# A change to a kernel

A Trainium2 kernel in raw Bass. Each change is traced through the code before it is run; then its result is given, and at the end why.

## The kernel

This version passes the check below. Parts that the changes do not touch are left out, as marked.

~~~python
from contextlib import ExitStack
import concourse.bass as bass
from concourse import mybir
ALU = mybir.AluOpType
ACT = mybir.ActivationFunctionType
AX_X = mybir.AxisListType.X
F32 = mybir.dt.float32
F32R = mybir.dt.float32r
I32 = mybir.dt.int32
P = 128
Q = 32
NEG = -1e30
EPS = 1e-5
def build(nc, x, itok, cond_w, cond_b, cond_v, gamma, beta, fc1_q, fc1_s, fc1_b, fc2_q, fc2_s, fc2_b, out):
    B, S, D = x.shape
    F = fc1_q.shape[1]
    NJ = S // P
    ND = D // P
    NF = F // P
    NG = NF // ND
# ... lines 21 to 27 stand in the diff
            return ctx.enter_context(nc.sbuf_tensor(name, shape, dt))
        def sem(name):
            return ctx.enter_context(nc.semaphore(name))
        with ExitStack() as raw:
            q1, s1, q2, s2 = (raw.enter_context(nc.sbuf_tensor(name, shape, dt)) for name, shape, dt in (
                ("fc1_codes", [P, ND, F], I32), ("fc1_scaled", [P, ND, F], F32),
                ("fc2_codes", [P, NF, D], I32), ("fc2_scaled", [P, NF, D], F32)))
        w1_hi = sb("w1_hi", [P, ND, F], F32R)
        w1_lo = sb("w1_lo", [P, ND, F], F32R)
        w2_hi = sb("w2_hi", [P, NF, D], F32R)
        w2_lo = sb("w2_lo", [P, NF, D], F32R)
        wc_hi = sb("wc_hi", [P, ND, P], F32R)
        wc_lo = sb("wc_lo", [P, ND, P], F32R)
        hT_hi = sb("hT_hi", [P, ND, S], F32R)
        hT_lo = sb("hT_lo", [P, ND, S], F32R)
        xt = [sb(f"x{p}", [P, NJ, D]) for p in range(2)]
        scratch = sb("scratch", [P, NJ * SLOT])
        xs_hi = [sb(f"xs_hi{i}", [P, D], F32R) for i in range(2)]
        xs_lo = [sb(f"xs_lo{i}", [P, D], F32R) for i in range(2)]
        with ExitStack() as shared:
            h_f = [shared.enter_context(nc.sbuf_tensor(f"h_f{i}", [P, S], F32)) for i in range(2)]
        part_hi = sb("part_hi", [P, S], F32R)
        part_lo = sb("part_lo", [P, S], F32R)
        coef = sb("coef", [P, S], F32R)
        u_rows = sb("u_rows", [P, D], F32R)
        u_sums = sb("u_sums", [P, Q])
        e_all = sb("e_all", [P, NJ, Q])
        y_f = [sb(f"y_f{i}", [P, S]) for i in range(2)]
        y_hi = [sb(f"y_hi{i}", [P, S], F32R) for i in range(2)]
        y_lo = [sb(f"y_lo{i}", [P, S], F32R) for i in range(2)]
        b2h = sb("b2h", [P, D])
        ident = sb("ident", [P, P])
        v_bc = sb("v_bc", [P, P])
        sgn = sb("sgn", [P, P])
        ident_q = sb("ident_q", [P, Q])
        row_kind = sb("row_kind", [P, 4])
        sgn_blk = sb("sgn_blk", [P, NJ])
        pen_sel = sb("pen_sel", [P, NJ])
        pen_own = sb("pen_own", [P, NJ])
        ones = sb("ones", [P, Q])
        b1c = sb("b1c", [P, 1])
        v_col = sb("v_col", [P, 1])
        gam = sb("gam", [P, ND])
        bet = sb("bet", [P, ND])
        b1 = sb("b1", [P, NF])
        tok_i = sb("tok_i", [P, B], I32)
        tok = sb("tok", [P, B])
        is0 = sb("is0", [P, B])
        is1 = sb("is1", [P, B])
# ... lines 77 to 82 stand in the diff
        par = sb("par", [P, B, 8])
        cur = sb("cur", [P, 8])
        pen_p = sb("pen_p", [P, P])
        columns4 = sb("columns4", [P, 12 * NJ])
        taken = iter(range(12))
        def small():
            k = next(taken)
            return columns4[:, k * NJ:(k + 1) * NJ]
        pen_c = small()
        blk_max = small()
        s_col = small()
# ... lines 94 to 96 left out
        dcnt = small()
        c_row = small()
        stats = sb("stats", [P, NJ, 6])
        mv = sb("mv", [P, NJ, 2])
        ve = small()
        nt = small()
        rs_i = small()
        rstd = [small() for _ in range(2)]
        th = scratch[:, 0:S]
        sc_row = scratch[:, SLOT:SLOT + S]
        fwd = scratch[:, 2 * SLOT:2 * SLOT + S + 1]
# ... lines 108 to 115 stand in the diff
            return ap.rearrange("p (j n) -> p j n", j=NJ)
        def f32(ap):
            return ap.bitcast(F32)
        def bank(name):
            return ctx.enter_context(nc.psum_tensor(name, [P, 512], F32))
# ... lines 121 to 126 stand in the diff
        bias_in = sem("bias_in")
        x_in = [[sem(f"x_in{p}_{J}") for J in range(NJ)] for p in range(2)]
        stored = [sem(f"stored{J}") for J in range(NJ)]
        pool_const = sem("pool_const")
        dve_const = sem("dve_const")
# ... lines 132 to 138 stand in the diff
        xt_ready = sem("xt_ready")
        at_done = sem("at_done")
        tanh_done = sem("tanh_done")
        sc_mm = sem("sc_mm")
        sc_ready = sem("sc_ready")
        args_ready = sem("args_ready")
        exp_done = sem("exp_done")
        pc_ready = sem("pc_ready")
        xs_ready = sem("xs_ready")
        xs_used = sem("xs_used")
        usum_done = sem("usum_done")
# ... lines 150 to 159 left out
        h_ready = sem("h_ready")
# ... lines 161 to 169 left out
        final_done = sem("final_done")
        last_rows = sem("last_rows")
        LAST = 2 * NF - 4
        PE_PLAN = {3: [("T", 0)], 4: [("AT", 0), ("T", 1)], 5: [("AT", 1), ("T", 2)], 6: [("AT", 2), ("T", 3)],
                   7: [("AT", 3)], 8: [("SC", 0)], 14: [("USUM", 0), ("U", 0)], 16: [("DSUM", 0)],
                   18: [("PZ", 0)], 19: [("PZ", 1)], 20: [("PZ", 2)], 21: [("PZ", 3)]}
        ACT_PLAN = {3: [("XT", 0)], 4: [("XT", 1)], 5: [("XT", 2)], 6: [("XT", 3)], 7: [("TANH", 0)],
                    8: [("SC", 0)], 12: [("EXP", 0)], 14: [("U", 0)], 18: [("PZ", 0)], 19: [("PZ", 1)],
                    20: [("PZ", 2)], 21: [("PZ", 3)]}
        DVE_PLAN = {3: [("XT", 0)], 4: [("XT", 1)], 5: [("XT", 2)], 6: [("XT", 3)], 7: [("PAR", 0)],
                    8: [("SCAN", 0)], 9: [("COLS", 0)], 10: [("ROWMAX", 0)], 11: [("ARGS", 0)], 12: [("XS", 0)],
# ... lines 181 to 199 stand in the diff
            return isinstance(b, int) and b == B - 1
# ... lines 201 to 223 stand in the diff
            x_dram = x.rearrange("b (j p) d -> (b j) p d", p=P)
            out_dram = out.rearrange("b (j p) d -> (b j) p d", p=P)
            def load_x(a, p):
                for J in range(NJ):
                    sp.dma_start(xt[p][:, J, :], x_dram[bass.ds(a * NJ + J, 1), :, :].rearrange("a p d -> p (a d)")).then_inc(x_in[p][J], 16)
# ... lines 229 to 251 stand in the diff
                for J in range(NJ):
                    sp.wait_ge(stored[J], b * 16)
                    sp.dma_start(xt[p][:, J, :], x_dram[bass.ds((b + 1) * NJ + J, 1), :, :].rearrange("a p d -> p (a d)")).then_inc(x_in[p][J], 16)
            with sp.Fori(0, B // 2 - 1) as i:
                turn(i * 2 + 1, 0)
                turn(i * 2 + 2, 1)
            for b in (B - 2, B - 1):
                for J in range(NJ):
                    store(b, b % 2, J)
            for J in range(NJ):
                sp.wait_ge(stored[J], 16 * B)
        @block.gpsimd
        def _(pool):
            done = [0]
            def link(ins):
# ... lines 267 to 310 stand in the diff
                stage_a(i * 2 + 2, 0)
# ... lines 312 to 328 stand in the diff
                act.wait_ge(sc_mm, a + 1)
                copy(sc_row, a_ps[0][:]).then_inc(sc_ready, 1)
            def exps(a, _):
                act.wait_ge(args_ready, a + 1)
                nc.scalar.activation(e_all[:, :, 0:3], e_arg[:].rearrange("p (j o) -> p j o", o=1).to_broadcast([P, NJ, 3]),
                                     ACT.Exp).then_inc(exp_done, 1)
                nc.scalar.activation(c_f, c_f, ACT.Exp, bias=m_col[:, 0:1]).then_inc(exp_done, 1)
                for J in range(NJ):
                    blk = p_f[:, J * P:(J + 1) * P]
                    nc.scalar.activation(blk, blk, ACT.Exp, bias=s_col[:, J:J + 1]).then_inc(exp_done, 1)
            def u_hi_part(a, _):
                act.wait_ge(u_done, a + 1)
                copy(u_rows[:], a_ps[0][:]).then_inc(u_hi, 1)
            def pool_rows(a, J):
                if J == 0:
                    act.wait_ge(c_ready, a + 1)
                act.wait_ge(pz_done, a * NJ + (J + 1))
                nc.scalar.activation(pooled[J], a_ps[J % 2][:], ACT.Copy, scale=c_row[:, J:J + 1]).then_inc(pooled_done, 1)
            def h_scaled(a, c):
                act.wait_ge(h_tr, a * ND + (c + 1))
                if c >= 2:
                    act.wait_ge(hT_done, a * ND + (c - 1))
                nc.scalar.activation(h_f[c % 2][:], a_ps[c % 2][:], ACT.Identity, bias=bet[:, c:c + 1],
                                     scale=gam[:, c:c + 1]).then_inc(h_affine, 1)
            steps = {"XT": xt_hi_part, "TANH": tanh, "SC": scores, "EXP": exps, "U": u_hi_part, "PZ": pool_rows}
            def silu(b, k):
                act.wait_ge(fc1_done, b * NF + (k + 1))
# ... lines 356 to 365 stand in the diff
                nc.scalar.activation(hi, wf, ACT.Copy, scale=1.0 if g < ND else 0.5).then_inc(w_unit[g], 1)
# ... lines 367 to 379 stand in the diff
                            steps[name](b + 1, n)
                if with_a:
# ... lines 382 to 391 stand in the diff
            for c in range(ND):
                h_scaled(0, c)
            ffn(0, True, True)
            ffn(1, True)
            with act.Fori(1, B // 2 - 1) as i:
                ffn(i * 2, True)
                ffn(i * 2 + 1, True)
            ffn(B - 2, True)
            ffn(B - 1, False)
        @block.vector
        def _(dve):
            v = nc.vector
            done = [0]
            def link(ins):
                done[0] += 1
                ins.then_inc(dve_const, 1)
# ... lines 408 to 444 stand in the diff
                def count(self, ins):
                    self.n += 1
                    ins.then_inc(dve_step, 1)
                def wait(self):
                    dve.wait_ge(dve_step, self.base + self.n)
                def __call__(self, ins):
                    self.count(ins)
                    self.wait()
# ... lines 453 to 462 stand in the diff
                v.tensor_tensor(lo, xt[p][:, n, :], f32(hi), ALU.subtract).then_inc(xs_ready, 1)
            def params(a, _, p, ch):
                flat = par[:].rearrange("p b k -> p (b k)")
                ch(v.tensor_copy(cur[:], flat[:, bass.ds(a * 8, 8)]))
                ch(v.tensor_scalar(pen_p[:], sgn[:], cur[:, 0:1], NEG, ALU.is_equal, ALU.mult))
                ch(v.tensor_scalar(pen_c[:], sgn_blk[:], cur[:, 0:1], NEG, ALU.is_equal, ALU.mult))
                ch(v.tensor_tensor(pen_c[:], pen_c[:], pen_own[:], ALU.min))
            def scans(a, _, p, ch):
                dve.wait_ge(sc_ready, a + 1)
                ch(v.memset(fwd[:, 0:1], NEG))
                ch(v.memset(bwd[:, S:S + 1], NEG))
                ch(v.tensor_tensor_scan(fwd[:, 1:S + 1], sc_row, sc_row, NEG, ALU.max, ALU.max))
                ch(v.tensor_tensor_scan(bwd[:, 0:S][:, ::-1], sc_row[:, ::-1], sc_row[:, ::-1], NEG, ALU.max, ALU.max))
            def columns(a, _, p, ch):
                ch(v.tensor_reduce(blk_max[:], by_block(sc_row), AX_X, ALU.max))
                ch(v.tensor_tensor(by_block(th), by_block(sc_row), ident[:].rearrange("p (o n) -> p o n", o=1).to_broadcast([P, NJ, P]), ALU.mult))
                ch(v.tensor_reduce(s_col[:], by_block(th), AX_X, ALU.add))
                ch(v.tensor_tensor(e_arg[:], s_col[:], blk_max[:], ALU.subtract))
                ch(v.tensor_tensor(m_sel[:], blk_max[:], pen_sel[:], ALU.add))
                ch(v.tensor_reduce(m_col[:], m_sel[:], AX_X, ALU.max))
            def row_max(a, _, p, ch):
                ch(v.tensor_tensor(th, fwd[:, 0:S], bwd[:, 1:S + 1], ALU.max))
                ch(v.tensor_scalar(sc_row, fwd[:, 1:S + 1], cur[:, 1:2], None, ALU.add))
                ch(v.scalar_tensor_tensor(sc_row, bwd[:, 0:S], cur[:, 2:3], sc_row, ALU.add, ALU.max))
                ch(v.scalar_tensor_tensor(sc_row, th, cur[:, 3:4], sc_row, ALU.add, ALU.max))
            def exp_args(a, _, p, ch):
                ch(v.tensor_tensor(by_block(p_f), pen_p[:].rearrange("p (o n) -> p o n", o=1).to_broadcast([P, NJ, P]), by_block(sc_row), ALU.subtract))
                v.tensor_tensor(by_block(c_f), pen_c[:].rearrange("p (n o) -> p n o", o=1).to_broadcast([P, NJ, P]), by_block(sc_row),
                                ALU.subtract).then_inc(args_ready, 1)
            def split_pc(a, _, p, ch):
                dve.wait_ge(exp_done, a * 6 + 6)
                ch(v.tensor_copy(part_hi[:], p_f))
                ch(v.tensor_tensor(part_lo[:], p_f, f32(part_hi[:]), ALU.subtract))
                ch(v.tensor_copy(coef[:], c_f))
                v.scalar_tensor_tensor(coef[:], f32(coef[:]), row_kind[:, 1:2], c_f, ALU.mult, ALU.add).then_inc(pc_ready, 1)
            def move_usum(a, _, p, ch):
                dve.wait_ge(usum_done, a + 1)
                v.tensor_scalar(u_sums[:], a_ps[1][:, 0:1].to_broadcast([P, Q]), row_kind[:, 3:4], None, ALU.mult).then_inc(usum_ready, 1)
            def row_scale(a, _, p, ch):
                dve.wait_ge(dsum_done, a + 1)
                ch(v.tensor_tensor(by_block(th[:, 0:P]), by_block(a_ps[1][:, 0:P]),
                                   ident_q[:].rearrange("p (o n) -> p o n", o=1).to_broadcast([P, NJ, Q]), ALU.mult))
                ch(v.tensor_reduce(dcnt[:], by_block(th[:, 0:P]), AX_X, ALU.add))
                ch(v.tensor_tensor(dcnt[:], dcnt[:], cur[:, 4:4 + NJ], ALU.mult))
                v.reciprocal(c_row[:], dcnt[:]).then_inc(c_ready, 1)
            def split_u(a, _, p, ch):
                dve.wait_ge(u_hi, a + 1)
                v.scalar_tensor_tensor(u_rows[:], f32(u_rows[:]), row_kind[:, 2:3], a_ps[0][:], ALU.mult, ALU.add).then_inc(u_ready, 1)
# ... lines 511 to 513 left out
            def row_rstd(a, _, p, ch):
# ... lines 515 to 518 left out
                ch(v.tensor_tensor(ve[:], mv[:, :, 1], ve[:], ALU.add))
                ch(v.tensor_scalar(rs_i[:].bitcast(I32), ve[:].bitcast(I32), 1, None, ALU.logical_shift_right))
                ch(v.tensor_scalar(rstd[0][:].bitcast(I32), rs_i[:].bitcast(I32), -1.0, float(0x5f3759df), ALU.mult, ALU.add))
                for n in range(3):
                    y, new = rstd[n % 2], rstd[(n + 1) % 2]
                    ch(v.tensor_tensor(nt[:], y[:], y[:], ALU.mult))
                    ch(v.scalar_tensor_tensor(nt[:], nt[:], -0.5, ve[:], ALU.mult, ALU.mult))
                    ch(v.scalar_tensor_tensor(new[:], nt[:], 1.5, y[:], ALU.add, ALU.mult))
            def normalise(a, _, p, ch):
                for J in range(NJ):
                    dve.wait_ge(res_added, a * NJ + (J + 1))
                    v.tensor_scalar(pooled[J], pooled[J], mv[:, J, 0:1], rstd[1][:, J:J + 1], ALU.subtract,
                                    ALU.mult).then_inc(h_ready, 1)
            def split_h(a, c):
                dve.wait_ge(h_affine, a * ND + (c + 1))
                if c == 0 and not is_first(a):
                    dve.wait_ge(fc1_done, a * NF)
                f = h_f[c % 2][:]
                v.tensor_copy(hT_hi[:, c, :], f).then_inc(hT_hi_done, 1)
                dve.wait_ge(hT_hi_done, a * ND + (c + 1))
                v.tensor_tensor(hT_lo[:, c, :], f, f32(hT_hi[:, c, :]), ALU.subtract).then_inc(hT_done, 1)
            steps = {"XT": xt_lo_part, "PAR": params, "SCAN": scans, "COLS": columns, "ROWMAX": row_max,
                     "ARGS": exp_args, "PC": split_pc, "USUM": move_usum, "DSUM": row_scale,
                     "XS": split_x, "U": split_u, "LN": row_stats, "RSTD": row_rstd, "H": normalise}
            def dequantise(g):
# ... lines 544 to 549 stand in the diff
                    dve.wait_ge(fc2_done, b * NF + (k - 1))
                v.tensor_copy(y_hi[k % 2][:], y_f[k % 2][:]).then_inc(yhi_done, 1)
                dve.wait_ge(yhi_done, b * NF + (k + 1))
                v.tensor_tensor(y_lo[k % 2][:], y_f[k % 2][:], f32(y_hi[k % 2][:]), ALU.subtract).then_inc(split_done, 1)
            def finish(b, p):
                if not is_last(b):
                    dve.wait_ge(fc2_done, b * NF + NF)
                for r in range(NJ):
                    if is_last(b):
                        dve.wait_ge(last_rows, r + 1)
                    dve.wait_ge(bias_added, b * NJ + (r + 1))
                    v.tensor_tensor(xt[p][:, r, :], z_ps[r][:], xt[p][:, r, :], ALU.add).then_inc(final_done, 1)
# ... lines 562 to 569 stand in the diff
                    if first:
                        for name, g in DVE_LATE.get(h, []):
# ... lines 572 to 578 stand in the diff
                if with_a:
                    assert ch.n == A_STEPS, ch.n
                    for c in range(ND):
                        split_h(b + 1, c)
# ... lines 583 to 593 stand in the diff
            ffn(0, 0, True, True)
            ffn(1, 1, True)
            with dve.Fori(1, B // 2 - 1) as i:
                ffn(i * 2, 0, True)
                ffn(i * 2 + 1, 1, True)
            ffn(B - 2, 0, True)
            ffn(B - 1, 1, False)
        @block.tensor
        def _(pe):
            mm = nc.tensor.matmul
            def transpose_x(a, s, p):
# ... lines 605 to 625 stand in the diff
            def quadrant(q):
                return slice(q * Q, (q + 1) * Q), dict(tile_position=(0, q * Q))
            def u_sum(a, _, p):
                pe.wait_ge(exp_done, a * 6 + 1)
                for L in range(NJ):
                    rows, place = quadrant(L)
                    last = mm(a_ps[0][rows, :], e_all[:, L, :], xt[p][:, L, :], start=True, stop=True, **place)
                last.then_inc(u_done, 1)
            def e_sums(a, _, p):
                pe.wait_ge(exp_done, a * 6 + 1)
                for L in range(NJ):
                    rows, place = quadrant(L)
                    last = mm(a_ps[1][rows, 0:2], e_all[:, L, :], ones[:, 0:2], start=True, stop=True, **place)
                last.then_inc(usum_done, 1)
            def p_sums(a, _, p):
                pe.wait_ge(exp_done, a * 6 + 6)
                pe.wait_ge(usum_ready, a + 1)
                for n, (left, right) in enumerate(((ones, p_f), (u_sums, c_f))):
                    for q in range(P // Q):
                        rows, place = quadrant(q)
                        last = mm(by_block(a_ps[1][rows, 0:P]), left[:], by_block(right)[:, :, rows],
                                  start=(n == 0), stop=(n == 1), **place)
                last.then_inc(dsum_done, 1)
            def pool_block(a, J, p):
                o, cols = a_ps[J % 2][:], slice(J * P, (J + 1) * P)
# ... lines 651 to 653 left out
                elif J == 1:
# ... lines 655 to 658 left out
                hi, lo = xs_buffers(a, J)
                mm(o, part_hi[:, cols], hi, start=True, stop=False)
                mm(o, part_hi[:, cols], lo, start=False, stop=False)
                mm(o, part_lo[:, cols], hi, start=False, stop=False).then_inc(xs_used, 1)
                mm(o, coef[:, cols], u_rows[:], start=False, stop=True).then_inc(pz_done, 1)
            def transpose_h(a, c):
                if c == 0:
                    pe.wait_ge(h_ready, a * NJ + NJ)
                if c >= 2:
                    pe.wait_ge(h_affine, a * ND + (c - 1))
                for J in range(NJ):
                    last = nc.tensor.transpose(a_ps[c % 2][:, J * P:(J + 1) * P], pooled[J][:, c * P:(c + 1) * P], ident[:])
                last.then_inc(h_tr, 1)
            steps = {"T": transpose_x, "AT": project, "SC": scores, "U": u_sum, "USUM": e_sums, "DSUM": p_sums,
                     "PZ": pool_block}
# ... lines 674 to 685 stand in the diff
                last.then_inc(fc1_done, 1)
            def fc2(b, k):
                if is_first(b) and k % NG == 0:
                    pe.wait_ge(w_unit[ND + k // NG], 3)
                pe.wait_ge(split_done, b * NF + (k + 1))
                if k == 0 and not is_first(b):
                    pe.wait_ge(final_done, b * NJ)
                for r in range(NJ):
                    rows = slice(r * P, (r + 1) * P)
                    mm(z_ps[r][:], y_hi[k % 2][:, rows], w2_hi[:, k, :], start=(k == 0), stop=False)
                    mm(z_ps[r][:], y_hi[k % 2][:, rows], w2_lo[:, k, :], start=False, stop=False)
                    last = mm(z_ps[r][:], y_lo[k % 2][:, rows], w2_hi[:, k, :], start=False, stop=(k == NF - 1))
                    if is_last(b) and k == NF - 1:
                        last.then_inc(last_rows, 1)
                if not (is_last(b) and k == NF - 1):
                    last.then_inc(fc2_done, 1)
            def ffn(b, p, with_a):
                for h in range(LAST):
# ... lines 704 to 707 left out
                    if with_a:
                        for name, n in PE_PLAN.get(h, []):
                            steps[name](b + 1, n, 1 - p)
                if with_a:
                    transpose_h(b + 1, 0)
                    transpose_h(b + 1, 1)
                fc2(b, NF - 2)
                if with_a:
                    transpose_h(b + 1, 2)
                    transpose_h(b + 1, 3)
                fc2(b, NF - 1)
# ... lines 719 to 725 stand in the diff
                transpose_h(0, c)
            fc1(0, 0)
            fc1(0, 1)
            ffn(0, 0, True)
            ffn(1, 1, True)
            with pe.Fori(1, B // 2 - 1) as i:
                ffn(i * 2, 0, True)
                ffn(i * 2 + 1, 1, True)
            ffn(B - 2, 0, True)
            ffn(B - 1, 1, False)
# ... lines 736 to 738 left out
def kernel(**inputs):
# ... lines 740 to 745 left out
    for name in _INS:
        a = _np.ascontiguousarray(inputs[name])
        arrays[f"in_{name}_dram"] = a
        args.append(nc.dram_tensor(f"in_{name}_dram", a.shape, _mybir.dt.from_np(a.dtype), kind="ExternalInput").ap())
    shape = arrays["in_x_dram"].shape
    args.append(nc.dram_tensor("out_0_dram", shape, _mybir.dt.float32, kind="ExternalOutput").ap())
# ... lines 752 to 754 left out
~~~

## The check

Each version is built for the chip and then run in the instruction-level simulator with its race detector on. The run must end, and the outputs must be finite and agree with the reference within bounds. A version can fail by a data race, a semaphore race, a deadlock, NaN or inf, wrong values, a read of memory that it has not written, or a refusal by the build. The simulator fills memory that was never written with NaN and refuses most reads of bytes that still belong to an earlier tile.

## Change 1, to the kernel above

~~~diff
--- before.py
+++ after.py
@@ -21,7 +21,7 @@
     assert tuple(cond_w.shape) == (D, P)
     assert S == 512 and D == 512 and NJ == 4 and ND == 4 and NF == 16 and B % 2 == 0
     SLOT = 514
-    POOL_CONSTS = 15
+    POOL_CONSTS = 7
     A_STEPS = 50
     with ExitStack() as ctx:
         def sb(name, shape, dt=F32):
@@ -77,6 +77,8 @@
         row_i = sb("row_i", [P, NJ], I32)
         blk_i = sb("blk_i", [P, NJ], I32)
         blk_d = sb("blk_d", [P, NJ])
+        part_i = sb("part_i", [P, 2], I32)
+        part_f = sb("part_f", [P, 2])
         row_f = sb("row_f", [P, NJ])
         row_a = sb("row_a", [P, NJ])
         row_b = sb("row_b", [P, NJ])
@@ -108,8 +110,6 @@
         bwd = scratch[:, 3 * SLOT:3 * SLOT + S + 1]
         p_f = scratch[:, 2 * SLOT:2 * SLOT + S]
         c_f = scratch[:, 3 * SLOT:3 * SLOT + S]
-        kinds = scratch[:, 0:4 * P].rearrange("p (k n) -> p k n", k=4)
-        kinds_d = scratch[:, 2 * SLOT:2 * SLOT + 4 * P].rearrange("p (k n) -> p k n", k=4)
         pooled = [scratch[:, J * SLOT:J * SLOT + D] for J in range(NJ)]
         wc_f = scratch[:, SLOT:SLOT + ND * P]
         def by_block(ap):
@@ -121,6 +121,7 @@
         z_ps = [bank(f"z_ps{r}") for r in range(NJ)]
         y_ps = [bank(f"y_ps{i}") for i in range(2)]
         a_ps = [bank(f"a_ps{i}") for i in range(2)]
+        wc_in = sem("wc_in")
         cond_in = sem("cond_in")
         const_in = sem("const_in")
         tok_in = sem("tok_in")
@@ -132,7 +133,6 @@
         dve_step = sem("dve_step")
         cond_ready = sem("cond_ready")
         w_in = [sem(f"w_in{g}") for g in range(2 * ND)]
-        codes_f = sem("codes_f")
         w_unit = [sem(f"w_unit{g}") for g in range(2 * ND)]
         xt_tr = sem("xt_tr")
         xt_hi = sem("xt_hi")
@@ -181,19 +181,17 @@
                     13: [("PC", 0)], 14: [("USUM", 0)], 15: [("U", 0), ("XS", 1)], 16: [("DSUM", 0)],
                     18: [("LN", 0), ("XS", 2)], 19: [("LN", 1), ("XS", 3)], 20: [("LN", 2)], 21: [("LN", 3)],
                     22: [("RSTD", 0)], 23: [("H", 0)]}
-        PE_FIRST = [("T", 0), ("T", 1), ("AT", 0), ("T", 2), ("AT", 1), ("T", 3), ("AT", 2), ("AT", 3), ("SC", 0),
-                    ("USUM", 0), ("U", 0), ("DSUM", 0),
+        PE_FIRST = [("AT", 0), ("AT", 1), ("AT", 2), ("AT", 3), ("SC", 0), ("USUM", 0), ("U", 0), ("DSUM", 0),
                     ("PZ", 0), ("PZ", 1), ("PZ", 2), ("PZ", 3)]
-        ACT_FIRST = [("XT", 0), ("XT", 1), ("XT", 2), ("XT", 3), ("TANH", 0), ("C", 0), ("SC", 0), ("C", 1), ("H", 0),
-                     ("C", 2), ("EXP", 0), ("H", 1), ("U", 0), ("C", 3), ("H", 2), ("PZ", 0), ("PZ", 1),
-                     ("PZ", 2), ("PZ", 3), ("H", 3), ("C", 4)]
-        DVE_FIRST = [("XT", 0), ("XT", 1), ("KINDS", 0), ("XT", 2), ("XT", 3), ("PAR", 0), ("XS", 0),
-                     ("SCAN", 0), ("COLS", 0), ("ROWMAX", 0), ("ARGS", 0), ("XS", 1), ("USUM", 0), ("PC", 0),
-                     ("U", 0), ("XS", 2), ("XS", 3), ("DSUM", 0), ("L", 0), ("L", 1), ("LN", 0), ("LN", 1), ("LN", 2), ("LN", 3),
-                     ("RSTD", 0), ("H", 0), ("L", 2)]
-        POOL_FIRST = [0, 1, 2, 3]
-        DVE_LATE = {0: [("D", 5)], 1: [("D", 6)], 2: [("L", 5)], 7: [("L", 6)], 13: [("D", 7)], 20: [("L", 7)]}
-        ACT_LATE = {0: [("H", 5)], 2: [("H", 6)], 15: [("H", 7)]}
+        ACT_FIRST = [("XT", 0), ("XT", 1), ("XT", 2), ("XT", 3), ("TANH", 0), ("SC", 0), ("W", 0), ("EXP", 0), ("U", 0),
+                     ("PZ", 0), ("PZ", 1), ("PZ", 2), ("W", ND), ("PZ", 3)]
+        DVE_FIRST = [("XT", 0), ("XT", 1), ("XT", 2), ("XT", 3), ("PAR", 0), ("D", 0), ("SCAN", 0), ("COLS", 0),
+                     ("ROWMAX", 0), ("ARGS", 0), ("XS", 0), ("XS", 1), ("USUM", 0), ("PC", 0), ("U", 0), ("DSUM", 0),
+                     ("XS", 2), ("XS", 3), ("L", 0), ("LN", 0), ("D", ND), ("LN", 1), ("LN", 2), ("LN", 3),
+                     ("RSTD", 0), ("H", 0), ("L", ND)]
+        DVE_LATE = {0: [("D", 1)], 1: [("D", 5)], 2: [("L", 1)], 3: [("D", 2), ("L", 5)], 4: [("D", 6)], 5: [("L", 2)],
+                    6: [("L", 6)], 15: [("D", 3)], 16: [("D", 7)], 17: [("L", 3)], 19: [("L", 7)]}
+        ACT_LATE = {1: [1], 2: [5], 4: [2], 5: [6], 16: [3], 17: [7]}
         def is_first(a):
             return isinstance(a, int) and a == 0
         def is_last(b):
@@ -201,23 +199,15 @@
         def xs_buffers(a, n):
             return (hT_hi[:, n, :], hT_lo[:, n, :]) if is_first(a) else (xs_hi[n % 2][:], xs_lo[n % 2][:])
         def xt_buffers(a, s):
-            if is_first(a) and s % 2:
-                return y_ps[0], y_hi[0], y_lo[0]
-            return a_ps[0], part_hi, part_lo
-        def xt_behind(a):
-            return 2 if is_first(a) else 1
+            if is_first(a):
+                return z_ps[s][:], hT_hi[:, s, :], hT_lo[:, s, :]
+            return a_ps[0][:], part_hi[:], part_lo[:]
         def w_views(g):
+            part = slice((g % ND) * NG, (g % ND + 1) * NG)
             if g < ND:
-                return q1[:, g, :], s1[:, g, :], w1_hi[:, g, :], w1_lo[:, g, :]
-            rows = slice((g - ND) * NG, (g - ND + 1) * NG)
-            return tuple(t[:, rows, :].rearrange("p k d -> p (k d)") for t in (q2, s2, w2_hi, w2_lo))
-        def w_lo_part(engine, e, g):
-            _, wf, hi, lo = w_views(g)
-            e.wait_ge(w_unit[g], 2)
-            if g < ND:
-                engine.tensor_tensor(lo, wf, f32(hi), ALU.subtract).then_inc(w_unit[g], 1)
-            else:
-                engine.scalar_tensor_tensor(lo, wf, 0.5, f32(hi), ALU.mult, ALU.subtract).then_inc(w_unit[g], 1)
+                cols = slice(part.start * P, part.stop * P)
+                return tuple(t[:, :, cols] for t in (q1, s1, w1_hi, w1_lo))
+            return tuple(t[:, part, :] for t in (q2, s2, w2_hi, w2_lo))
         block = ctx.enter_context(nc.Block())
         @block.sync
         def _(sp):
@@ -229,23 +219,27 @@
             def store(b, p, J):
                 sp.wait_ge(final_done, b * NJ + (J + 1))
                 sp.dma_start(out_dram[bass.ds(b * NJ + J, 1), :, :].rearrange("a p d -> p (a d)"), xt[p][:, J, :]).then_inc(stored[J], 16)
-            sp.dma_start(tok_i[:], itok.rearrange("(o d) -> o d", o=1).to_broadcast([P, B])).then_inc(tok_in, 16)
-            sp.dma_start(wc_f.rearrange("p (c a) -> p c a", c=ND), cond_w.rearrange("(c p) a -> p c a", p=P)).then_inc(cond_in, 16)
+            def load_w1(g):
+                cols = slice(g * NG * P, (g + 1) * NG * P)
+                sp.dma_start(q1[:, :, cols], fc1_q[:, cols].rearrange("(c p) f -> p c f", p=P)).then_inc(w_in[g], 16)
+                sp.dma_start(s1[:, :, cols], fc1_s[:, cols].rearrange("(o k) f -> o k f", o=1).to_broadcast([P, ND, NG * P])).then_inc(w_in[g], 16)
+            def load_w2(g):
+                rows = slice(g * NG, (g + 1) * NG)
+                sp.dma_start(q2[:, rows, :], fc2_q[g * NG * P:(g + 1) * NG * P, :].rearrange("(k p) d -> p k d", p=P)).then_inc(w_in[ND + g], 16)
+                sp.dma_start(s2[:, rows, :], fc2_s[rows, :].rearrange("(o k) d -> o k d", o=1).to_broadcast([P, NG, D])).then_inc(w_in[ND + g], 16)
             load_x(0, 0)
-            sp.dma_start(v_col[:], cond_v.rearrange("(p o) -> p o", o=1)).then_inc(cond_in, 16)
-            sp.dma_start(b1c[:], cond_b.rearrange("(p o) -> p o", o=1)).then_inc(cond_in, 16)
+            load_w1(0)
+            load_w2(0)
             sp.dma_start(gam[:], gamma.rearrange("(c p) -> p c", p=P), allow_slow_non_contiguous=True).then_inc(const_in, 16)
             sp.dma_start(bet[:], beta.rearrange("(c p) -> p c", p=P), allow_slow_non_contiguous=True).then_inc(const_in, 16)
             sp.dma_start(b1[:], fc1_b.rearrange("(c p) -> p c", p=P), allow_slow_non_contiguous=True).then_inc(const_in, 16)
             sp.dma_start(b2h[:], fc2_b.rearrange("(o d) -> o d", o=1).to_broadcast([P, D])).then_inc(bias_in, 16)
-            for c in range(ND):
-                sp.dma_start(q1[:, c, :], fc1_q[c * P:(c + 1) * P, :]).then_inc(w_in[c], 16)
-                sp.dma_start(s1[:, c, :], fc1_s[c:c + 1, :].to_broadcast([P, F])).then_inc(w_in[c], 16)
-            for g in range(ND):
-                rows = slice(g * NG, (g + 1) * NG)
-                sp.dma_start(q2[:, rows, :], fc2_q[g * NG * P:(g + 1) * NG * P, :].rearrange("(k p) d -> p k d", p=P)).then_inc(w_in[ND + g], 16)
-                sp.dma_start(s2[:, rows, :], fc2_s[rows, :].rearrange("(o k) d -> o k d", o=1).to_broadcast([P, NG, D])).then_inc(w_in[ND + g], 16)
+            load_w1(1)
+            load_w2(1)
             load_x(1, 1)
+            for g in range(2, ND):
+                load_w1(g)
+                load_w2(g)
             def turn(b, p):
                 for J in range(NJ):
                     store(b - 1, p, J)
@@ -267,44 +261,32 @@
                 done[0] += 1
                 ins.then_inc(pool_const, 1)
                 pool.wait_ge(pool_const, done[0])
+            link(nc.gpsimd.iota(row_i[:], pattern=[[P, NJ]], base=0, channel_multiplier=1))
+            link(nc.gpsimd.iota(blk_i[:], pattern=[[1, NJ]], base=0, channel_multiplier=0))
             link(nc.gpsimd.memset(ident[:], 0.0))
             link(nc.gpsimd.affine_select(out=ident[:], in_=ident[:], compare_op=ALU.not_equal, fill=1.0, base=0,
                                          pattern=[[-1, P]], channel_multiplier=1))
-            link(nc.gpsimd.iota(row_i[:], pattern=[[P, NJ]], base=0, channel_multiplier=1))
             link(nc.gpsimd.memset(sgn[:], 0.0))
             link(nc.gpsimd.affine_select(out=sgn[:], in_=sgn[:], compare_op=ALU.is_ge, fill=1.0, base=0,
                                          pattern=[[-1, P]], channel_multiplier=1))
             link(nc.gpsimd.affine_select(out=sgn[:], in_=sgn[:], compare_op=ALU.is_ge, fill=-1.0, base=0,
                                          pattern=[[1, P]], channel_multiplier=-1))
-            link(nc.gpsimd.iota(blk_i[:], pattern=[[1, NJ]], base=0, channel_multiplier=0))
-            link(nc.gpsimd.memset(kinds, 0.0))
-            for L in range(NJ):
-                link(nc.gpsimd.memset(kinds[:, 0, L * Q:(L + 1) * Q], float(L)))
-            for kind, row, value in ((1, 2, -1.0), (2, 1, -1.0), (3, 0, 1.0)):
-                link(nc.gpsimd.memset(kinds[:, kind, :].rearrange("p (q n) -> p q n", n=Q)[:, :, row:row + 1], value))
             assert done[0] == POOL_CONSTS
-            def scale_codes(g):
-                q, sc, _, _ = w_views(g)
-                pool.wait_ge(codes_f, g + 1)
-                nc.gpsimd.tensor_tensor(sc, q.bitcast(F32), sc, ALU.mult).then_inc(w_unit[g], 1)
             def residual(a, p, J):
                 pool.wait_ge(pooled_done, a * NJ + (J + 1))
                 nc.gpsimd.tensor_tensor(xt[p][:, J, :], xt[p][:, J, :], pooled[J], ALU.add).then_inc(res_added, 1)
             def bias(a, p, J):
                 pool.wait_ge(res_added, a * NJ + (J + 1))
+                if J == 0:
+                    pool.wait_ge(h_ready, a * NJ + NJ)
                 nc.gpsimd.tensor_tensor(xt[p][:, J, :], xt[p][:, J, :], b2h[:], ALU.add).then_inc(bias_added, 1)
             def stage_a(a, p):
                 for J in range(NJ):
                     residual(a, p, J)
-                if is_first(a):
-                    w_lo_part(nc.gpsimd, pool, 3)
-                    scale_codes(ND)
                 for J in range(NJ):
                     bias(a, p, J)
             pool.wait_ge(bias_in, 16)
             link(nc.gpsimd.tensor_scalar(b2h[:], b2h[:], 0.5, None, ALU.mult))
-            for g in POOL_FIRST:
-                scale_codes(g)
             stage_a(0, 0)
             with pool.Fori(0, B // 2 - 1) as i:
                 stage_a(i * 2 + 1, 1)
@@ -312,17 +294,21 @@
             stage_a(B - 1, 1)
         @block.scalar
         def _(act):
+            act.dma_start(wc_f.rearrange("p (c a) -> p c a", c=ND), cond_w.rearrange("(c p) a -> p c a", p=P)).then_inc(wc_in, 16)
+            act.dma_start(tok_i[:], itok.rearrange("(o d) -> o d", o=1).to_broadcast([P, B])).then_inc(tok_in, 16)
+            act.dma_start(v_col[:], cond_v.rearrange("(p o) -> p o", o=1)).then_inc(cond_in, 16)
+            act.dma_start(b1c[:], cond_b.rearrange("(p o) -> p o", o=1)).then_inc(cond_in, 16)
             def copy(o, i):
                 return nc.scalar.activation(o, i, ACT.Copy)
             def xt_hi_part(a, s):
                 act.wait_ge(xt_tr, a * NJ + (s + 1))
-                if s >= xt_behind(a):
-                    act.wait_ge(at_done, a * NJ + (s + 1 - xt_behind(a)))
+                if s >= 1 and not is_first(a):
+                    act.wait_ge(at_done, a * NJ + s)
                 bank, hi, _ = xt_buffers(a, s)
-                copy(hi[:], bank[:]).then_inc(xt_hi, 1)
+                copy(hi, bank).then_inc(xt_hi, 1)
             def tanh(a, _):
                 if is_first(a):
-                    act.wait_ge(cond_in, 16 * 3)
+                    act.wait_ge(cond_in, 16 * 2)
                 act.wait_ge(at_done, a * NJ + NJ)
                 nc.scalar.activation(th, a_ps[1][:], ACT.Tanh, bias=b1c[:, 0:1]).then_inc(tanh_done, 1)
             def scores(a, _):
@@ -356,10 +342,6 @@
                 if k >= 2 or not is_first(b):
                     act.wait_ge(split_done, b * NF + (k - 1))
                 nc.scalar.activation(y_f[k % 2][:], y_ps[k % 2][:], ACT.Silu, bias=b1[:, k:k + 1]).then_inc(silu_done, 1)
-            def float_codes(g):
-                q = w_views(g)[0]
-                act.wait_ge(w_in[g], 32)
-                nc.scalar.activation(q.bitcast(F32), q, ACT.Copy, bias=-128.0).then_inc(codes_f, 1)
             def w_hi_part(g):
                 _, wf, hi, _ = w_views(g)
                 act.wait_ge(w_unit[g], 1)
@@ -367,13 +349,11 @@
             def ffn(b, with_a, first=False):
                 for k in range(2):
                     silu(b, k)
-                    if first and k == 0:
-                        w_hi_part(ND)
                 for h in range(LAST):
                     if h % 2 == 0:
                         silu(b, h // 2 + 2)
                     if first:
-                        for _, g in ACT_LATE.get(h, []):
+                        for g in ACT_LATE.get(h, []):
                             w_hi_part(g)
                     if with_a:
                         for name, n in ACT_PLAN.get(h, []):
@@ -382,10 +362,8 @@
                     for c in range(ND):
                         h_scaled(b + 1, c)
             for name, n in ACT_FIRST:
-                if name == "H":
+                if name == "W":
                     w_hi_part(n)
-                elif name == "C":
-                    float_codes(n)
                 else:
                     steps[name](0, n)
             act.wait_ge(const_in, 16 * 3)
@@ -408,37 +386,41 @@
                 dve.wait_ge(dve_const, done[0])
             link(v.memset(e_all[:], 0.0))
             link(v.memset(ones[:], 1.0))
-            dve.wait_ge(tok_in, 16)
-            link(v.tensor_copy(tok[:], tok_i[:]))
-            link(v.tensor_scalar(is0[:], tok[:], 0.0, None, ALU.is_equal))
-            link(v.tensor_scalar(is1[:], tok[:], 1.0, None, ALU.is_equal))
-            link(v.tensor_tensor(par[:, :, 0], is1[:], is0[:], ALU.subtract))
-            link(v.tensor_scalar(par[:, :, 1], tok[:], 0.0, NEG, ALU.not_equal, ALU.mult))
-            link(v.tensor_scalar(par[:, :, 2], tok[:], 1.0, NEG, ALU.not_equal, ALU.mult))
-            link(v.tensor_scalar(par[:, :, 3], par[:, :, 0], 0.0, NEG, ALU.not_equal, ALU.mult))
-            dve.wait_ge(pool_const, 3)
+            dve.wait_ge(pool_const, 2)
+            link(v.tensor_scalar(part_i[:, 0:1], row_i[:, 0:1], 5, None, ALU.logical_shift_right))
+            link(v.tensor_scalar(part_i[:, 1:2], row_i[:, 0:1], Q - 1, None, ALU.bitwise_and))
+            link(v.tensor_copy(part_f[:], part_i[:]))
+            for kind, row, value in ((1, 2, -1.0), (2, 1, -1.0), (3, 0, 1.0)):
+                link(v.tensor_scalar(row_kind[:, kind:kind + 1], part_f[:, 1:2], float(row), value, ALU.is_equal, ALU.mult))
+            link(v.tensor_copy(blk_d[:], blk_i[:]))
+            link(v.tensor_scalar(blk_d[:], blk_d[:], part_f[:, 0:1], None, ALU.subtract))
+            link(v.tensor_scalar(sgn_blk[:], blk_d[:], 1.0, -1.0, ALU.min, ALU.max))
+            link(v.tensor_scalar(pen_sel[:], blk_d[:], 0.0, NEG, ALU.not_equal, ALU.mult))
+            link(v.tensor_scalar(pen_own[:], blk_d[:], 0.0, NEG, ALU.is_equal, ALU.mult))
             link(v.tensor_copy(row_f[:], row_i[:]))
             link(v.tensor_scalar(row_a[:], row_f[:], float(S - 2), None, ALU.subtract))
             link(v.tensor_scalar(row_b[:], row_f[:], -1.0, 1.0, ALU.mult, ALU.add))
-            for J in range(NJ):
-                cnt = par[:, :, 4 + J]
-                link(v.tensor_scalar(cnt, is0[:], row_a[:, J:J + 1], float(S - 1), ALU.mult, ALU.add))
-                link(v.scalar_tensor_tensor(cnt, is1[:], row_b[:, J:J + 1], cnt, ALU.mult, ALU.add))
-            dve.wait_ge(cond_in, 16 * 3)
-            link(v.tensor_copy(v_bc[:], v_col[:, 0:1].to_broadcast([P, P])))
+            dve.wait_ge(wc_in, 16)
             wc_flat = [t[:].rearrange("p c a -> p (c a)") for t in (wc_hi, wc_lo)]
             link(v.tensor_copy(wc_flat[0], wc_f))
             v.tensor_tensor(wc_flat[1], wc_f, f32(wc_flat[0]), ALU.subtract).then_inc(cond_ready, 1)
-            def partition_kinds():
+            def token_params():
+                dve.wait_ge(tok_in, 16)
+                link(v.tensor_copy(tok[:], tok_i[:]))
+                link(v.tensor_scalar(is0[:], tok[:], 0.0, None, ALU.is_equal))
+                link(v.tensor_scalar(is1[:], tok[:], 1.0, None, ALU.is_equal))
+                link(v.tensor_tensor(par[:, :, 0], is1[:], is0[:], ALU.subtract))
+                link(v.tensor_scalar(par[:, :, 1], tok[:], 0.0, NEG, ALU.not_equal, ALU.mult))
+                link(v.tensor_scalar(par[:, :, 2], tok[:], 1.0, NEG, ALU.not_equal, ALU.mult))
+                link(v.tensor_scalar(par[:, :, 3], par[:, :, 0], 0.0, NEG, ALU.not_equal, ALU.mult))
+                for J in range(NJ):
+                    cnt = par[:, :, 4 + J]
+                    link(v.tensor_scalar(cnt, is0[:], row_a[:, J:J + 1], float(S - 1), ALU.mult, ALU.add))
+                    link(v.scalar_tensor_tensor(cnt, is1[:], row_b[:, J:J + 1], cnt, ALU.mult, ALU.add))
+                dve.wait_ge(cond_in, 16 * 2)
+                link(v.tensor_copy(v_bc[:], v_col[:, 0:1].to_broadcast([P, P])))
                 dve.wait_ge(pool_const, POOL_CONSTS)
-                link(v.tensor_tensor(kinds_d, kinds, ident[:].rearrange("p (o n) -> p o n", o=1).to_broadcast([P, 4, P]), ALU.mult))
-                link(v.tensor_reduce(row_kind[:], kinds_d, AX_X, ALU.add))
                 link(v.tensor_reduce(ident_q[:], ident[:].rearrange("p (q n) -> p n q", n=Q), AX_X, ALU.add))
-                link(v.tensor_copy(blk_d[:], blk_i[:]))
-                link(v.tensor_scalar(blk_d[:], blk_d[:], row_kind[:, 0:1], None, ALU.subtract))
-                link(v.tensor_scalar(sgn_blk[:], blk_d[:], 1.0, -1.0, ALU.min, ALU.max))
-                link(v.tensor_scalar(pen_sel[:], blk_d[:], 0.0, NEG, ALU.not_equal, ALU.mult))
-                link(v.tensor_scalar(pen_own[:], blk_d[:], 0.0, NEG, ALU.is_equal, ALU.mult))
             class Chain:
                 def __init__(self, a):
                     self.base, self.n = a * A_STEPS, 0
@@ -453,10 +435,12 @@
             def xt_lo_part(a, s, p, ch):
                 dve.wait_ge(xt_hi, a * NJ + (s + 1))
                 bank, hi, lo = xt_buffers(a, s)
-                v.tensor_tensor(lo[:], bank[:], f32(hi[:]), ALU.subtract).then_inc(xt_ready, 1)
+                v.tensor_tensor(lo, bank, f32(hi), ALU.subtract).then_inc(xt_ready, 1)
             def split_x(a, n, p, ch):
                 dve.wait_ge(x_in[p][n], a * 8 + (16 - 8 * p))
-                if not is_first(a):
+                if is_first(a):
+                    dve.wait_ge(at_done, NJ)
+                else:
                     dve.wait_ge(xs_used, a * NJ + (n - 1))
                 hi, lo = xs_buffers(a, n)
                 ch(v.tensor_copy(hi, xt[p][:, n, :]))
@@ -544,6 +528,13 @@
                 q, sc, _, _ = w_views(g)
                 dve.wait_ge(w_in[g], 32)
                 v.scalar_tensor_tensor(sc, q, -128.0, sc, ALU.add, ALU.mult).then_inc(w_unit[g], 1)
+            def w_lo_part(g):
+                _, wf, hi, lo = w_views(g)
+                dve.wait_ge(w_unit[g], 2)
+                if g < ND:
+                    v.tensor_tensor(lo, wf, f32(hi), ALU.subtract).then_inc(w_unit[g], 1)
+                else:
+                    v.scalar_tensor_tensor(lo, wf, 0.5, f32(hi), ALU.mult, ALU.subtract).then_inc(w_unit[g], 1)
             def split_y(b, k):
                 dve.wait_ge(silu_done, b * NF + (k + 1))
                 if k >= 2 or not is_first(b):
@@ -562,8 +553,6 @@
             def ffn(b, p, with_a, first=False):
                 ch = Chain(b + 1)
                 split_y(b, 0)
-                if first:
-                    w_lo_part(v, dve, ND)
                 for h in range(LAST + 1):
                     if h % 2 == 0:
                         split_y(b, h // 2 + 1)
@@ -572,7 +561,7 @@
                             if name == "D":
                                 dequantise(g)
                             else:
-                                w_lo_part(v, dve, g)
+                                w_lo_part(g)
                     if with_a:
                         for name, n in DVE_PLAN.get(h, []):
                             steps[name](b + 1, n, 1 - p, ch)
@@ -583,11 +572,13 @@
                 finish(b, p)
             ch = Chain(0)
             for name, n in DVE_FIRST:
-                if name == "L":
-                    w_lo_part(v, dve, n)
-                elif name == "KINDS":
-                    partition_kinds()
+                if name == "D":
+                    dequantise(n)
+                elif name == "L":
+                    w_lo_part(n)
                 else:
+                    if name == "PAR":
+                        token_params()
                     steps[name](0, n, 0, ch)
             for c in range(ND):
                 split_h(0, c)
@@ -605,21 +596,28 @@
                 if s == 0:
                     for J in range(NJ):
                         pe.wait_ge(x_in[p][J], a * 8 + (16 - 8 * p))
-                if s >= xt_behind(a):
-                    pe.wait_ge(xt_ready, a * NJ + (s + 1 - xt_behind(a)))
+                if s >= 1:
+                    pe.wait_ge(xt_ready, a * NJ + s)
                 bank = xt_buffers(a, s)[0]
                 for J in range(NJ):
                     last = nc.tensor.transpose(bank[:, J * P:(J + 1) * P], xt[p][:, J, s * P:(s + 1) * P], ident[:])
                 last.then_inc(xt_tr, 1)
+            def transpose_first_x():
+                for J in range(NJ):
+                    pe.wait_ge(x_in[0][J], 16)
+                    for s in range(ND):
+                        last = nc.tensor.transpose(xt_buffers(0, s)[0][:, J * P:(J + 1) * P], xt[0][:, J, s * P:(s + 1) * P], ident[:])
+                        if J == NJ - 1:
+                            last.then_inc(xt_tr, 1)
             def project(a, s, p):
                 pe.wait_ge(xt_ready, a * NJ + (s + 1))
                 if s == 0 and is_first(a):
                     pe.wait_ge(cond_ready, 1)
                 o = a_ps[1][:]
                 _, hi, lo = xt_buffers(a, s)
-                mm(o, wc_hi[:, s, :], hi[:], start=(s == 0), stop=False)
-                mm(o, wc_hi[:, s, :], lo[:], start=False, stop=False)
-                mm(o, wc_lo[:, s, :], hi[:], start=False, stop=(s == ND - 1)).then_inc(at_done, 1)
+                mm(o, wc_hi[:, s, :], hi, start=(s == 0), stop=False)
+                mm(o, wc_hi[:, s, :], lo, start=False, stop=False)
+                mm(o, wc_lo[:, s, :], hi, start=False, stop=(s == ND - 1)).then_inc(at_done, 1)
             def scores(a, _, p):
                 pe.wait_ge(tanh_done, a + 1)
                 mm(a_ps[0][:], v_bc[:], th, start=True, stop=True).then_inc(sc_mm, 1)
@@ -674,12 +672,12 @@
             def fc1(b, k):
                 if k >= 2 or not is_first(b):
                     pe.wait_ge(silu_done, b * NF + (k - 1))
+                if is_first(b) and k % NG == 0:
+                    pe.wait_ge(w_unit[k // NG], 3)
                 o, cols = y_ps[k % 2][:], slice(k * P, (k + 1) * P)
                 for c in range(ND):
                     if k == 0:
                         pe.wait_ge(hT_done, b * ND + (c + 1))
-                        if is_first(b):
-                            pe.wait_ge(w_unit[c], 3)
                     mm(o, w1_hi[:, c, cols], hT_hi[:, c, :], start=(c == 0), stop=False)
                     mm(o, w1_hi[:, c, cols], hT_lo[:, c, :], start=False, stop=False)
                     last = mm(o, w1_lo[:, c, cols], hT_hi[:, c, :], start=False, stop=(c == ND - 1))
@@ -719,7 +717,8 @@
                 if with_a:
                     fc1(b + 1, 0)
                     fc1(b + 1, 1)
-            pe.wait_ge(pool_const, 2)
+            pe.wait_ge(pool_const, 4)
+            transpose_first_x()
             for name, n in PE_FIRST:
                 steps[name](0, n, 0)
             for c in range(ND):
~~~

### Trace

**Step 1. Inventory, in diff order.**
- `POOL_CONSTS` 15 to 7.
- New `part_i`, `part_f`; `kinds`, `kinds_d` (views of `scratch`) removed.
- New semaphore `wc_in`; `codes_f` removed.
- FIRST and LATE tables rewritten for PE, ACT, DVE; `POOL_FIRST` removed.
- `xt_buffers` for a=0: banks `z_ps[s]`, `hT_hi/lo[:, s, :]`. `xt_behind` is gone.
- `w_views`: w1 groups become 512-column parts of all four c; `w_lo_part` moves to DVE only.
- SP: `load_w1`/`load_w2`, new order; the `wc_f`, `tok_i`, `v_col`, `b1c` loads move to ACT.
- Pool: iotas first, `kinds` and `scale_codes` removed, `bias` waits `h_ready`.
- ACT: `cond_in` wait 32; `float_codes` removed; "W" steps.
- DVE: partition constants from shifts; token work and `v_bc` move into `token_params`, called at "PAR"; `split_x` waits `at_done`; `dequantise` used in the first pass.
- PE: `pool_const` wait 4, `transpose_first_x`, `w_unit[k // NG]` waits in `fc1`.

**Step 2. Space.** Weights take 131072 bytes per partition (the raw stack closes, so `w1_hi`... reuse its bytes). With wc 4096, hT 16384, xt 16384, scratch 8224, xs 8192, part/coef/u_rows 8192, y 12288, b2h 2048, four 128-wide tiles 2048 and the small ones about 1532, the sum is about 210460 plus 48 per batch row. Usable is about 212992. Growth is 16 bytes of data. B is not printed, so no exact total, but the growth is tiny.

**Step 3. Pool constants.** Count: `row_i` 1, `blk_i` 2, `ident` memset 3, select 4, `sgn` 5, 6, 7. The assert of 7 holds. DVE waits 2 before `row_i`/`blk_i`; PE waits 4 before `ident`; `token_params` waits 7 before `ident_q`, and `params` reads `sgn` after that. The `b2h` link is count 8, behind the others. All three waits match their data.

**Step 4. Partition constants.** `part_i[:,0]` = p >> 5, `part_i[:,1]` = p & 31; both are int32 on VectorE in SBUF. `row_kind` columns 1, 2, 3 are written. Is column 0 still read? Printed readers use 1:2, 2:3 and 3:4; `blk_d` now uses `part_f[:, 0:1]`. Each instruction is followed by `link`'s wait, so same-engine reads are covered.

**Step 5. `wc_f` in scratch 514..1025.** The ACT queue DMA increments `wc_in` by 16, and DVE waits 16. `sc_row` shares those bytes: ACT writes it after `sc_mm` 1, which follows `tanh_done`, `at_done` 4 and PE's `cond_ready` 1. `cond_ready` comes from the second read of `wc_f`, and the first was awaited. Ordered. `tok_in` 16 and `cond_in` 32 (two DMAs) are full counts.

**Step 6. First transposes.** For J=0..3 PE waits `x_in[0][J]` 16 and writes column block J of z_ps[0..3]. At J=3 four increments raise `xt_tr` 1..4. ACT reads `z_ps[s]` after s+1, while PE may write z_ps[s+1], another bank. DVE reads `z_ps[s]` after `xt_hi` s+1, when ACT is in the next bank. Each s has its own hT slice, so dropping the `at_done` wait for a=0 costs nothing. `split_x` then overwrites hT: `dve.wait_ge(at_done, NJ)` covers the projection's reads.

**Step 7. What did the old order of `v_bc` protect?** Formerly `link(v.tensor_copy(v_bc...))` preceded the `cond_ready` increment on DVE, so PE's `cond_ready` wait covered it. Now `cond_ready` fires right after the `wc_lo` subtraction, and `v_bc` is written in `token_params`. Its place in DVE_FIRST: XT 0, 1, 2, 3, then "PAR", where the call is made.

The reader is PE `scores(0)`:
- `pe.wait_ge(tanh_done, 1)`, then `mm(a_ps[0][:], v_bc[:], th, ...)`.
- `tanh_done` 1 comes from ACT `tanh`, which waits `cond_in` 32 and `at_done` 4.
- `at_done` 4 comes from PE `project(0, 3)`, which waits `xt_ready` 4 and earlier `cond_ready` 1.
- `xt_ready` 4 comes from DVE ("XT", 3), before `token_params` begins.

Could another wait order it? PE's other waits to this point are `pool_const` 4 and `x_in`. ACT's are `xt_tr` and `cond_in`, a DMA semaphore showing that `v_col` landed, not that DVE copied it. No semaphore raised by the `v_bc` copy (`dve_const`) is waited on by PE or ACT in the printed path. The write and the matmul read are unordered.

**Step 8. How close in time?** After XT 3, DVE runs 7 linked small instructions and 8 for the counts, fifteen round trips, then the `v_bc` copy. In parallel PE does three 512-column matmuls and ACT one tanh of 512. The two paths are of similar length, so the matmul may even read `v_bc` never written, which would show NaN. In either order the pair is unordered, which the race detector concerns itself with.

**Step 9. Other reads of moved data.** `par`, `cur`, `pen_p` are read by DVE only, after `token_params`. `ident_q` is a DVE reader too. `ones` and `e_all` memsets precede `cond_ready`, so PE is covered. `b1c` is covered by ACT's `cond_in` 32. Only `v_bc` crosses engines without a covering wait.

**Step 10. Weights.** Group g=0: DVE waits `w_in[0]` 32, writes `s1`, unit 1; ACT writes `w1_hi` over `q1`, unit 2; DVE writes `w1_lo` over `s1`, unit 3. The views have equal slices, so the overlay stays elementwise in the same group. `fc1` waits at k=0, 4, 8, 12 for units 0..3; `fc2` for units 4..7.
Prologue: ACT W0 follows SC, DVE L0 is after D0; ACT W4 sits after PZ 2, DVE D4 after LN 0, which needs only PZ 0. Late: D1 h0, W1 h1, L1 h2; last D7 h16, W7 h17, L7 h19. Each D precedes its W, which precedes its L. The PE lines placing `fc1` inside the h loop are left out, but the order shows no cycle.

**Step 11. Pool.** `stage_a` issues residuals 0..3 before `bias` waits `h_ready` 4. DVE's H waits only `res_added`, and `finish` waits `bias_added` later. No cycle.

**Step 12. Weighing.** Deadlock, counts and space come out clean on the printed lines. The one fault is `v_bc`: its DVE write has no ordering before PE's first `scores` matmul, on every schedule. A NaN from the same read is possible if PE gets there first, but the missing order is the certain part. The forecast is a data race on `v_bc`.

Verdict before the run: it fails with a data race (chance of passing: 5 in 100).

### Result

The version read memory that it had not written, or went out of bounds.

~~~text
RuntimeError: Attempt to read data for sbuf tensor v_bc (id: 41) accessed memory that's uninitialized
~~~

## Trying a fix

Step 7 found it. The message's `v_bc` (id 41) is the stationary operand of the first `scores` matmul. Moving its copy into `token_params`, behind the `cond_ready` increment, left `tanh_done` as the only guard. A separate semaphore restores the order without delaying the projection.

~~~diff
--- before.py
+++ after.py
@@ -133,4 +133,5 @@
         dve_step = sem("dve_step")
         cond_ready = sem("cond_ready")
+        v_ready = sem("v_ready")
         w_in = [sem(f"w_in{g}") for g in range(2 * ND)]
         w_unit = [sem(f"w_unit{g}") for g in range(2 * ND)]
@@ -419,5 +420,5 @@
                     link(v.scalar_tensor_tensor(cnt, is1[:], row_b[:, J:J + 1], cnt, ALU.mult, ALU.add))
                 dve.wait_ge(cond_in, 16 * 2)
-                link(v.tensor_copy(v_bc[:], v_col[:, 0:1].to_broadcast([P, P])))
+                v.tensor_copy(v_bc[:], v_col[:, 0:1].to_broadcast([P, P])).then_inc(v_ready, 1)
                 dve.wait_ge(pool_const, POOL_CONSTS)
                 link(v.tensor_reduce(ident_q[:], ident[:].rearrange("p (q n) -> p n q", n=Q), AX_X, ALU.add))
@@ -620,4 +621,6 @@
                 mm(o, wc_lo[:, s, :], hi, start=False, stop=(s == ND - 1)).then_inc(at_done, 1)
             def scores(a, _, p):
+                if is_first(a):
+                    pe.wait_ge(v_ready, 1)
                 pe.wait_ge(tanh_done, a + 1)
                 mm(a_ps[0][:], v_bc[:], th, start=True, stop=True).then_inc(sc_mm, 1)
~~~

The copy's completion raises `v_ready`, and PE waits for it before the first read of `v_bc`; later matmuls follow in PE order. The copy needs only DMA data and earlier DVE work, none of which waits for `scores`, so no cycle arises. `link` counts itself, so dropping one call upsets no count. One more semaphore is taken, and no SBUF bytes. A second fault hidden behind the first read remains the main risk. Chance of passing: 85 in 100.

The patched version passed the check.

The run confirms that waiting for the copy's completion removes the refused read, and the check found no second fault behind it; the patched version was not run on a chip. The word "guard" above is too strong for `tanh_done`: its chain reaches back on DVE only to ("XT", 3), so it did not order the copy at all. The patch cures the fault. It keeps the change's early `cond_ready`, and the first `scores` now waits behind the token chain that precedes the copy on DVE. The place of the PE wait before `tanh_done` does not matter.

## Why change 1 failed

In the kernel before the change, the copy was issued and awaited by `link` before the `cond_ready` increment, and `project` waits `cond_ready` before any `at_done`, so the tanh and `scores` came after it.

The rule that decides the case is the check's on reads of unwritten memory. The Trainium skill's overview says that engines synchronise only through semaphores, so on a chip the matmul could use stale bytes and give wrong scores; that was not run.

The trace in hindsight. Step 7 found the real pair and the missing wait. The error lies in how steps 8 and 12 weigh the symptom. Step 8 says "In either order the pair is unordered, which the race detector concerns itself with", and step 12 calls the missing order "the certain part" and forecasts a data race. The pair is indeed unordered, and the missing order is certain; what is false is step 12's forecast of the symptom. It assumed without checking that the detector would speak before the memory check. If the reader of a one-time write arrives first, the read itself meets uninitialised bytes. Step 8 saw that the matmul might come first but left it as a possibility.

Its timing stopped at "similar length". The count of fifteen round trips is right, but the `tok_in` and `cond_in` waits were left out, and it was not settled whether that chain outlasts the matmuls and the tanh; in this run it did. The symptom was also not the NaN that both steps name: the check refused the read.

To carry over. When a one-time write is moved past the semaphore increment that used to cover it, name the wait that still orders its first reader on another engine after the write. If none does, compare both paths: a reader that arrives first at bytes that nothing has written is in most cases refused as an uninitialised read rather than reported as a race.
